# A change to a kernel

A Trainium2 kernel in raw Bass. Each change is traced through the code before it is run; then its result is given, and at the end why.

## The inputs

The reference program's inputs, by name, type and shape:

~~~text
L0_attn_hidden_states: float32 [2, 512, 256]
L0_attn_Wq: float32 [256, 256]
L0_attn_Wk: float32 [256, 256]
L0_attn_Wv: float32 [256, 256]
L0_attn_Wb: float32 [256, 16]
L0_attn_bb: float32 [16]
L0_attn_Wo: float32 [256, 256]
L0_ffn_gate_w: float32 [64, 256]
L0_ffn_w_gate: float32 [64, 96, 256]
L0_ffn_w_up: float32 [64, 96, 256]
L0_ffn_w_down: float32 [64, 256, 96]
L1_attn_Wq: float32 [256, 256]
L1_attn_bq: float32 [256]
L1_attn_Wk: float32 [256, 256]
L1_attn_bk: float32 [256]
L1_attn_Wv: float32 [256, 256]
L1_attn_bv: float32 [256]
L1_attn_Wo: float32 [256, 256]
L1_attn_bo: float32 [256]
L1_ffn_gate_w: float32 [8, 256]
L1_ffn_w1: float32 [8, 512, 256]
L1_ffn_w2: float32 [8, 256, 512]
L1_ffn_w3: float32 [8, 512, 256]
~~~

## The kernel

This version passes the check below. Parts that the changes do not touch are left out, as marked.

~~~python
from contextlib import ExitStack
import numpy as np
import concourse.bass as bass
from concourse import mybir
ALU = mybir.AluOpType
ACT = mybir.ActivationFunctionType
# ... lines 7 to 12 stand in the diff
NT = N // P
KT = D // P
T = 512
H, HD = 16, 16
GH = 8
NI = T // P
UNITS = (H // GH) * (N // T)
SLOTS = 6
KR = SLOTS * HD
PART_A = (0, 0, 1, 1, 0, 2)
PART_B = (0, 1, 0, 1, 2, 0)
SB = 16
LEVELS = (16, 32, 64)
SCALE = HD ** -0.5
# ... lines 27 to 33 stand in the diff
ROWAT = {3: 0, 2: 512, 0: 896, 1: 1024}
def build_kernel(nc, a, out, stop):
    with ExitStack() as ctx:
        def sb(name, shape, dt=F32):
            return ctx.enter_context(nc.sbuf_tensor(name, shape, dt))
        def sem(name):
            return ctx.enter_context(nc.semaphore(name))
        scores = ctx.enter_context(nc.psum_tensor("scores", [P, 2, 3 * 512], F32))
        misc = ctx.enter_context(nc.psum_tensor("misc", [P, 2, 512], F32))
        X = sb("X", [P, NT, D])
        xnT = sb("xnT", [P, KT, N])
        stats = sb("stats", [P, NT, 6])
        mv = sb("mv", [P, NT, 2])
# ... lines 47 to 51 left out
        identf = cf[:, 0:128]
# ... lines 53 to 56 left out
        iota8 = cf[:, 1411:1419]
        onesf = cf[:, 1419:1420]
# ... lines 59 to 64 left out
        triu = cb[:, 512:640]
        onesb = cb[:, 640:768]
# ... lines 67 to 71 left out
        s_out, s_zf = sem("stored"), sem("slots_zeroed")
        zero = sb("zero", [P, 1024])
        base0 = cf[:, 1548:1612]
        ones2 = cf[:, 1612:1676]
        NZ = E0 * CAP * D // (P * 1024)
        xbuf = nc.dram_tensor("expert_rows", [E0 * CAP, D], F32, kind="Internal").ap()
# ... lines 78 to 83 stand in the diff
            def link(ins):
                count[0] += 1
                ins.then_inc(s, 1)
                eng.wait_ge(s, count[0])
            return link
        def dve_norm(dve, link, l, xn):
            for t in range(NT):
                ins = nc.vector.bn_stats(stats[:, t, :], X[:, t, :])
# ... lines 92 to 97 left out
            for t in range(NT):
                nc.vector.tensor_scalar(xn[:, t, :], X[:, t, :], mv[:, t, 0:1], rstd[:, t:t + 1],
                                        ALU.subtract, ALU.mult).then_inc(s_xn, 1)
        def act_std(act, l):
            act.wait_ge(s_var, l + 1)
            nc.scalar.activation(std[:], mv[:, :, 1], ACT.Sqrt, bias=eps[:, 0:1]).then_inc(s_std, 1)
# ... lines 104 to 121 left out
        with ExitStack() as att:
            def sba(name, shape, dt=F32):
                return att.enter_context(nc.sbuf_tensor(name, shape, dt))
# ... lines 125 to 163 left out
            s_sa, s_sc, s_fd, s_fa = sem("rows_ready"), sem("scores_ready"), sem("maxima_taken"), sem("exps_done")
# ... lines 165 to 167 left out
            s_den, s_ng, s_gt, s_g = sem("denominators"), sem("g_ready"), sem("g_turned"), sem("g_in_blocks")
            s_ed, s_lb, s_y, s_ys, s_z, s_z2, s_xt, s_xr = (sem("diag_stored"), sem("blocks_loaded"), sem("blocks_inverted"),
# ... lines 170 to 190 left out
            with nc.Block() as block:
                @block.tensor
                def _(pe):
# ... lines 194 to 196 left out
                    for w in range(8):
                        mt, half, c = w // 4, w // 2 % 2, w % 2
# ... lines 199 to 412 left out
                def _(dve):
# ... lines 414 to 595 left out
                def _(act):
# ... lines 597 to 602 left out
                    def rows(u, c):
# ... lines 604 to 606 left out
                        nc.scalar.copy(mrow[:, c, :], misc[0:96, c, 0:64].bitcast(BF16)).then_inc(s_mr, 1)
                    def exps(u, c, h):
                        k = use(c, u) + h
                        act.wait_ge(s_sc, k + 1)
# ... lines 611 to 614 left out
                    def key_softmax(u):
# ... lines 616 to 620 left out
                        nc.scalar.copy(bankT[:], misc[:, 0, :]).then_inc(s_dc, 1)
                    def copy_outputs(u, hh):
# ... lines 623 to 625 left out
                        else:
                            act.wait_ge(s_dt, min(u + 2, UNITS))
                        nc.scalar.copy(bankT[:], misc[:, hh, :]).then_inc(s_oc, 1)
                    rows(0, 0)
                    rows(0, 1)
                    key_softmax(0)
                    for u in range(UNITS):
                        for z in range(NZ // UNITS):
# ... lines 634 to 639 stand in the diff
                        for it in range(NI):
                            if it:
                                act.wait_ge(s_s, 3 * u + it)
                                nc.scalar.copy(bankT[:, 0:256], misc[:, 0, 0:256]).then_inc(s_sn, 1)
                            act.wait_ge(s_us, 4 * u + it + 1)
                            nc.scalar.copy(bankT[:, 256:512], misc[:, 1, 0:256]).then_inc(s_un, 1)
                        if u + 1 < UNITS:
# ... lines 647 to 656 left out
                def _(pool):
# ... lines 658 to 689 left out
                def _(sp):
# ... lines 691 to 698 left out
                    def store_parts(w):
                        mt, half, c = w // 4, w // 2 % 2, w % 2
# ... lines 701 to 718 left out
                    for u in range(UNITS):
# ... lines 720 to 729 left out
                        if u:
                            sp.wait_ge(s_y, u)
# ... lines 732 to 734 left out
                        sp.wait_ge(s_y, u + 1)
# ... lines 736 to 738 left out
                        for x, (dst, zeroed, loaded) in enumerate(((XT, s_z, s_xt), (XR, s_z2, s_xr))):
# ... lines 740 to 745 left out
                        if 1 <= u < UNITS - 1:
                            load_stacks(u + 1)
                    if stop == 1:
                        sp.wait_ge(s_xw, NT)
                        sp.dma_start(out.rearrange("(t p) d -> p t d", p=P), X[:]).then_inc(s_out, 16)
# ... lines 751 to 756 stand in the diff
            xn = sbm("xn_moe", [P, NT, D])
            gate0 = sbm("gate0", [P, KT, E0])
            pr = sbm("probs", [P, NT, E0])
            sel = sbm("sel", [P, NT, E0])
            selb = sbm("selb", [P, NT, E0], BF16)
# ... lines 762 to 767 left out
            m8 = sbm("m8", [P, NT, K0])
            V8g = sbm("V8g", [P, NT, K0])
# ... lines 770 to 773 left out
            NB = 4
            xg = sbm("xg", [P, NB, 2, D])
            wgu = sbm("wgu", [P, NB, KT, 2 * F0])
            wd = sbm("wd", [F0, NB, D])
            xgT = sbm("xgT", [P, 2, KT, CAP])
            sg = sbm("sg", [F0, 2, CAP])
            hT = sbm("hT", [F0, 2, CAP])
            yb = sbm("yb", [P, NB, 2, D])
            NG = 16
            gb = sbm("gb", [P, NG, D])
            s_gw, s_lg, s_sub, s_ex = sem("gate_loaded"), sem("logits"), sem("logits_shifted"), sem("logits_exp")
            s_sel, s_rk, s_idx, s_sc0, s_w8 = (sem("selected"), sem("ranks"), sem("slots_ready"), sem("rows_scattered"),
                                              sem("weights_ready"))
            s_ld = [sem(f"expert_loaded{j}") for j in range(NB)]
            s_t, s_xt0, s_gu, s_sl = sem("rows_turned"), sem("rows_copied"), sem("gate_up"), sem("silu_done")
            s_h, s_y0, s_yv = sem("hidden_ready"), sem("down_done"), sem("down_copied")
            s_st = [sem(f"y_stored{j}") for j in range(NB)]
            s_gb = [sem(f"gathered{j}") for j in range(NG)]
            s_acc = sem("row_added")
# ... lines 793 to 798 left out
            with nc.Block() as block:
                @block.tensor
                def _(pe):
# ... lines 802 to 823 left out
                    def down(j, e, wait):
                        pe.wait_ge(s_h, e + 1)
                        if wait:
                            pe.wait_ge(s_yv, e - 1)
                        for t in range(2):
                            ins = nc.tensor.matmul(scores[:, j % 2, 512 + t * D:512 + (t + 1) * D],
                                                   hT[:, j % 2, t * P:(t + 1) * P], wd[:, j, :], start=True, stop=True)
                        ins.then_inc(s_y0, 1)
                    def body(i, first, last):
                        for j in range(NB):
                            e = NB * i + j
                            if not (last and j == NB - 1):
                                turn((j + 1) % NB, i + (j + 1) // NB)
                            pe.wait_ge(s_xt0, e + 1)
                            for g in range(2):
                                for k in range(KT):
                                    ins = nc.tensor.matmul(scores[0:F0, j % 2, g * CAP:(g + 1) * CAP],
                                                           wgu[:, j, k, g * F0:(g + 1) * F0], xgT[:, j % 2, k, :],
                                                           start=(k == 0), stop=(k == KT - 1))
                            ins.then_inc(s_gu, 1)
                            if not (first and j == 0):
                                down((j - 1) % NB, e - 1, not (first and j < 3))
# ... lines 846 to 849 left out
                def _(dve):
# ... lines 851 to 854 left out
                    bc = [P, NT, E0]
# ... lines 856 to 870 left out
                    rk = scores[:, 1, 0:512].rearrange("p (t e) -> p t e", e=E0)
# ... lines 872 to 893 left out
                    def copy_down(j, e, n):
                        dve.wait_ge(s_y0, e + 1)
                        if n is not None:
                            dve.wait_ge(s_st[j], n * 16)
                        nc.vector.tensor_copy(yb[:, j].rearrange("p t d -> p (t d)"),
                                              scores[:, j % 2, 512:1024]).then_inc(s_yv, 1)
                    def body(i, first, last):
                        for j in range(NB):
                            e = NB * i + j
                            dve.wait_ge(s_sl, e + 1)
                            nc.vector.tensor_tensor(hT[:, j % 2, :], sg[:, j % 2, :], scores[0:F0, j % 2, CAP:2 * CAP],
                                                    ALU.mult).then_inc(s_h, 1)
                            if j:
                                copy_down(j - 1, e - 1, None if first else i)
                            elif not first:
                                copy_down(NB - 1, e - 1, None if isinstance(i, int) and i == 1 else i - 1)
                    steps(dve.Fori, E0 // NB, body)
                    copy_down(NB - 1, E0 - 1, E0 // NB - 1)
                    for g in range(NT * K0):
                        k, t = g // NT, g % NT
                        dve.wait_ge(s_gb[g % NG], 16 * (g // NG + 1))
                        if g >= NT:
                            dve.wait_ge(s_acc, g - NT + 1)
                        nc.vector.scalar_tensor_tensor(out=X[:, t, :], in0=gb[:, g % NG, :], scalar=w8[:, t, k:k + 1],
                                                       in1=X[:, t, :], op0=ALU.mult, op1=ALU.add).then_inc(s_acc, 1)
                    dve.wait_ge(s_acc, NT * K0)
                @block.scalar
                def _(act):
                    act_std(act, 1)
# ... lines 923 to 928 stand in the diff
                    def body(i, first, last):
                        for j in range(NB):
                            e = NB * i + j
                            if not (last and j == NB - 1):
                                copy_rows(j + 1, e + 1)
                            act.wait_ge(s_gu, e + 1)
                            nc.scalar.activation(sg[:, j % 2, :], scores[0:F0, j % 2, 0:CAP], ACT.Silu).then_inc(s_sl, 1)
                    copy_rows(0, 0)
                    steps(act.Fori, E0 // NB, body)
                @block.gpsimd
                def _(pool):
                    pool.wait_ge(s_idx, 2)
                    pool.wait_ge(s_zf, 16 * NZ)
                    for t in range(NT):
                        for k in range(K0):
                            pool.indirect_dma_start(
                                out=xbuf, out_offset=bass.IndirectOffsetOnAxis(ap=isc[:, t, k:k + 1], axis=0),
                                in_=xn[:, t, :], in_offset=None, bounds_check=E0 * CAP - 1,
                                oob_is_err=False).then_inc(s_sc0, 16)
                    for j in range(NB):
                        pool.wait_ge(s_st[j], 16 * (E0 // NB))
                    for g in range(NT * K0):
                        k, t = g // NT, g % NT
                        if g >= NG:
                            pool.wait_ge(s_acc, g - NG + 1)
                        pool.indirect_dma_start(
                            out=gb[:, g % NG, :], out_offset=None, in_=ybuf,
                            in_offset=bass.IndirectOffsetOnAxis(ap=ig[:, t, k:k + 1], axis=0),
                            bounds_check=E0 * CAP - 1, oob_is_err=True).then_inc(s_gb[g % NG], 16)
                @block.sync
                def _(sp):
                    sp.dma_start(gate0[:], a["gate0"].rearrange("(k p) n -> p k n", p=P)).then_inc(s_gw, 16)
                    def load_weights(j, e):
                        sp.dma_start(wgu[:, j], a["wgu0"][e].rearrange("p (k n) -> p k n", k=KT)).then_inc(s_ld[j], 16)
                        sp.dma_start(wd[:, j], a["wd0"][e]).then_inc(s_ld[j], 16)
                    def load_rows(j, e):
                        sp.dma_start(xg[:, j], xb_v[e].rearrange("(t p) d -> p t d", p=P)).then_inc(s_ld[j], 16)
                    for e in range(3):
                        load_weights(e, e)
                    sp.wait_ge(s_sc0, 16 * NT * K0)
                    for e in range(3):
                        load_rows(e, e)
                    def body(i, first, last):
                        for j in range(NB):
                            e = NB * i + j
                            if not (first and j == 0):
                                sp.wait_ge(s_y0, e)
                            if not (last and j > 0):
                                load_weights((j + 3) % NB, e + 3)
                                load_rows((j + 3) % NB, e + 3)
                            if not (first and j == 0):
                                jj = (j - 1) % NB
                                sp.wait_ge(s_yv, e)
                                sp.dma_start(yb_v[e - 1].rearrange("(t p) d -> p t d", p=P), yb[:, jj]).then_inc(s_st[jj], 16)
                    steps(sp.Fori, E0 // NB, body)
                    sp.wait_ge(s_yv, E0)
                    sp.dma_start(yb_v[E0 - 1].rearrange("(t p) d -> p t d", p=P), yb[:, NB - 1]).then_inc(s_st[NB - 1], 16)
                    if stop == 2:
                        sp.wait_ge(s_acc, NT * K0)
                        sp.dma_start(out.rearrange("(t p) d -> p t d", p=P), X[:]).then_inc(s_out, 16)
                        sp.wait_ge(s_out, 16)
        if stop == 2:
            return
        with ExitStack() as lin:
# ... lines 993 to 1019 stand in the diff
                        sp.wait_ge(s_out, 16)
                @block.tensor
                def _(pe):
                    pe_transposes(pe, 3, xn, xn_ready(pe, 2))
                    pe.wait_ge(s_xnT, 16)
                    pe.wait_ge(s_lw, 16 * 8)
                    for w in range(4):
                        mt, half = w // 2, w % 2
                        if w >= 2:
                            pe.wait_ge(s_cx, w - 1)
                        for c in range(3):
                            for k in range(KT):
                                ins = nc.tensor.matmul(scores[:, w % 2, c * T:(c + 1) * T], w1[:, c, k, mt * P:(mt + 1) * P],
                                                       xnT[:, k, half * T:(half + 1) * T],
                                                       start=(k == 0), stop=(k == KT - 1))
                        ins.then_inc(s_pr, 1)
                    pe.wait_ge(s_cx, 4)
                    for t in range(NT):
                        if t >= 2:
                            pe.wait_ge(s_xl, t - 1)
                        for k in range(KT):
                            ins = nc.tensor.matmul(misc[:, t % 2, 0:D], ctxT[:, k, t * P:(t + 1) * P], w1[:, 3, k, :],
                                                   start=(k == 0), stop=(k == KT - 1))
                        ins.then_inc(s_oo, 1)
                @block.scalar
                def _(act):
                    act_std(act, 2)
                    act_transposes(act, 3)
                    for w in range(4):
                        mt, r = w // 2, w % 2
                        act.wait_ge(s_pr, w + 1)
                        for x, c in ((0, 0), (1, 2)):
                            ins = nc.scalar.activation(relu[:, r, x, :], scores[:, r, c * T:(c + 1) * T], ACT.Relu,
                                                       bias=bias[:, c, mt:mt + 1])
                        ins.then_inc(s_re, 1)
                        act.wait_ge(s_lo, w + 1)
                        nc.scalar.activation(low[:, r], low[:, r], ACT.Exp).then_inc(s_ph, 1)
                @block.vector
                def _(dve):
                    link = chain(dve, s_kvr)
                    dve_norm(dve, link, 2, xn)
                    dve.wait_ge(s_lw, 16 * 8)
                    for w in range(4):
                        mt, half, r = w // 2, w % 2, w % 2
# ... lines 1064 to 1067 left out
                        ins.then_inc(s_lo, 1)
                        dve.wait_ge(s_ph, w + 1)
                        link(nc.vector.tensor_tensor(relu[:, r], relu[:, r], low[:, r], ALU.add))
                        link(nc.vector.scalar_tensor_tensor(out=kv[:, r, :], in0=scores[:, r, T:2 * T],
                                                            scalar=bias[:, 1, mt:mt + 1], in1=relu[:, r, 0, :],
                                                            op0=ALU.add, op1=ALU.mult))
                        link(nc.vector.tensor_tensor_scan(cum[:, r, :], onesf.to_broadcast([P, T]), kv[:, r, :],
                                                          0.0, ALU.mult, ALU.add))
                        nc.vector.scalar_tensor_tensor(out=ctxT[:, mt, half * T:(half + 1) * T], in0=cum[:, r, :],
                                                       scalar=SCALE, in1=relu[:, r, 1, :], op0=ALU.mult,
                                                       op1=ALU.mult).then_inc(s_cx, 1)
                    link(nc.vector.tensor_tensor(X[:], X[:], bo[:].unsqueeze(1).to_broadcast([P, NT, D]), ALU.add))
                    for t in range(NT):
                        dve.wait_ge(s_oo, t + 1)
                        nc.vector.tensor_tensor(X[:, t, :], misc[:, t % 2, 0:D], X[:, t, :], ALU.add).then_inc(s_xl, 1)
                    dve.wait_ge(s_xl, NT)
        if stop == 3:
            return
# ... lines 1086 to 1127 stand in the diff
                def _(pe):
                    pe_transposes(pe, 4, xn, xn_ready(pe, 3))
                    pe.wait_ge(s_xnT, 20)
                    pe.wait_ge(s_gw, 16)
                    for t in range(NT):
                        for k in range(KT):
# ... lines 1134 to 1188 stand in the diff
                    link(nc.vector.tensor_reduce(mx[:], pr[:], AX.X, ALU.add))
                    link(nc.vector.reciprocal(mx[:], mx[:]))
                    link(nc.vector.tensor_tensor(pr[:], pr[:], mx[:].unsqueeze(2).to_broadcast(bc), ALU.mult))
                    for t in range(NT):
                        ins = nc.vector.max(m8[:, t, :], pr[:, t, :])
                    link(ins)
# ... lines 1195 to 1234 stand in the diff
    r = np.arange(P)
    half = HD // 2
    inv = (np.float32(1.0) / np.power(np.float32(10000.0), np.arange(half, dtype=np.float32) / np.float32(half))).astype(np.float32)
    ang = (np.arange(T, dtype=np.float32)[:, None] * inv[None, :]).astype(np.float32)
    cos, sin = np.cos(ang).astype(np.float32), np.sin(ang).astype(np.float32)
    d = r % HD
    C = cos[:, d % half].T
    S = np.where(d[:, None] < half, -1.0, 1.0) * sin[:, d % half].T
# ... lines 1243 to 1251 left out
    first = strict.copy()
    first[0, 0] = 0
# ... lines 1254 to 1287 left out
~~~

## The check

Each version is built for the chip and then run in the instruction-level simulator with its race detector on. The run must end, and the outputs must be finite and agree with the reference within bounds. A version can fail by a data race, a semaphore race, a deadlock, NaN or inf, wrong values, a read of memory that it has not written, or a refusal by the build. The simulator fills memory that was never written with NaN and refuses most reads of bytes that still belong to an earlier tile.

## Change 1, to the kernel above

~~~diff
--- before.py
+++ after.py
@@ -7,6 +7,7 @@
 F32 = mybir.dt.float32
 BF16 = mybir.dt.bfloat16
 U32 = mybir.dt.uint32
+I32 = mybir.dt.int32
 AX = mybir.AxisListType
 P = 128
 N, D = 1024, 256
@@ -27,7 +28,9 @@
 EPS = 1e-5
 E0, F0, K0 = 64, 96, 8
 CAP = 2 * N * K0 // E0
-E1, F1 = 8, 512
+E1, F1, K1 = 8, 512, 2
+FT = F1 // P
+TL = N * K1 // P + E1 - 1
 BIG = 32768.0
 OFF = {0: 0, 1: 512, 3: 896, 2: 1024}
 WIDE = 10 * P
@@ -78,6 +81,12 @@
         ybuf = nc.dram_tensor("expert_outputs", [E0 * CAP, D], F32, kind="Internal").ap()
         xb_v = xbuf.rearrange("(e n) d -> e n d", e=E0)
         yb_v = ybuf.rearrange("(e n) d -> e n d", e=E0)
+        xs = nc.dram_tensor("sorted_rows", [TL * P, D], F32, kind="Internal").ap()
+        ys = nc.dram_tensor("sorted_outputs", [TL * P, D], F32, kind="Internal").ap()
+        xs_v = xs.rearrange("(t p) d -> t p d", p=P)
+        ys_v = ys.rearrange("(t p) d -> t p d", p=P)
+        s_zf1, s_w1 = sem("sorted_rows_zeroed"), sem("ffn1_weights")
+        NZ1 = -(-TL // 4)
         xb_z = xbuf.rearrange("(z p n) d -> z p (n d)", z=NZ, p=P)
         def chain(eng, s):
             count = [0]
@@ -634,6 +643,10 @@
                             if u == 0 and z == 0:
                                 act.wait_ge(s_ones, 2)
                             act.dma_start(xb_z[u * (NZ // UNITS) + z], zero[:]).then_inc(s_zf, 16)
+                        for z in range(NZ1 if u + 1 == UNITS else 0):
+                            n = min(4, TL - 4 * z)
+                            act.dma_start(xs[4 * z * P:(4 * z + n) * P, :].rearrange("(p n) d -> p (n d)", n=n),
+                                          zero[:, 0:n * D]).then_inc(s_zf1, 16)
                         if u + 1 < UNITS:
                             rows(u + 1, 0)
                             rows(u + 1, 1)
@@ -751,6 +764,12 @@
                         sp.wait_ge(s_out, 16)
         if stop == 1:
             return
+        w13 = sb("w13", [P, E1, KT, 2 * F1])
+        w2 = sb("w2", [P, E1, FT, D])
+        w1 = sb("w_lin", [P, 4, KT, D])
+        bias = sb("bias_lin", [P, 3, KT])
+        bo = sb("bo", [P, D])
+        s_lw = sem("lin_weights")
         with ExitStack() as moe:
             def sbm(name, shape, dt=F32):
                 return moe.enter_context(nc.sbuf_tensor(name, shape, dt))
@@ -923,6 +942,15 @@
                     act_transposes(act, 2)
                     act.wait_ge(s_sub, 1)
                     nc.scalar.activation(pr[:], pr[:], ACT.Exp).then_inc(s_ex, 1)
+                    for i, name in enumerate(("wk1", "wv1", "wq1", "wo1")):
+                        act.dma_start(w1[:, i], a[name].rearrange("(k p) n -> p k n", p=P)).then_inc(s_lw, 16)
+                    for i, name in enumerate(("bk1", "bv1", "bq1")):
+                        act.dma_start(bias[:, i, :], a[name].rearrange("(k p) -> p k", p=P),
+                                     allow_slow_non_contiguous=True).then_inc(s_lw, 16)
+                    act.dma_start(bo[:], a["bo1"].partition_broadcast(P)).then_inc(s_lw, 16)
+                    for e in range(E1):
+                        act.dma_start(w13[:, e], a["w13"][e].rearrange("p (k n) -> p k n", k=KT)).then_inc(s_w1, 16)
+                        act.dma_start(w2[:, e], a["w2"][e].rearrange("p (k n) -> p k n", k=FT)).then_inc(s_w1, 16)
                     def copy_rows(j, e):
                         act.wait_ge(s_t, e + 1)
                         nc.scalar.copy(xgT[:, j % 2].rearrange("p k n -> p (k n)"), misc[:, j % 2, :]).then_inc(s_xt0, 1)
@@ -993,27 +1021,18 @@
             def sbl(name, shape, dt=F32):
                 return lin.enter_context(nc.sbuf_tensor(name, shape, dt))
             xn = sbl("xn_lin", [P, NT, D])
-            w1 = sbl("w_lin", [P, 4, KT, D])
-            bias = sbl("bias_lin", [P, 3, KT])
-            bo = sbl("bo", [P, D])
             low = sbl("low", [P, 2, 2, T])
             relu = sbl("relu", [P, 2, 2, T])
             kv = sbl("kv", [P, 2, T])
             cum = sbl("cum", [P, 2, T])
             ctxT = sbl("ctxT", [P, KT, N])
             s_re = sem("lin_relu")
-            s_lw, s_pr, s_lo, s_ph, s_cx, s_oo, s_xl, s_kvr = (
-                sem("lin_weights"), sem("lin_projected"), sem("lin_low"), sem("lin_phi"), sem("lin_context"),
+            s_pr, s_lo, s_ph, s_cx, s_oo, s_xl, s_kvr = (
+                sem("lin_projected"), sem("lin_low"), sem("lin_phi"), sem("lin_context"),
                 sem("lin_out"), sem("lin_added"), sem("lin_chain"))
             with nc.Block() as block:
                 @block.sync
                 def _(sp):
-                    for i, name in enumerate(("wk1", "wv1", "wq1", "wo1")):
-                        sp.dma_start(w1[:, i], a[name].rearrange("(k p) n -> p k n", p=P)).then_inc(s_lw, 16)
-                    for i, name in enumerate(("bk1", "bv1", "bq1")):
-                        sp.dma_start(bias[:, i, :], a[name].rearrange("(k p) -> p k", p=P),
-                                     allow_slow_non_contiguous=True).then_inc(s_lw, 16)
-                    sp.dma_start(bo[:], a["bo1"].partition_broadcast(P)).then_inc(s_lw, 16)
                     if stop == 3:
                         sp.wait_ge(s_xl, NT)
                         sp.dma_start(out.rearrange("(t p) d -> p t d", p=P), X[:]).then_inc(s_out, 16)
@@ -1086,42 +1105,83 @@
         with ExitStack() as ffn:
             def sbf(name, shape, dt=F32):
                 return ffn.enter_context(nc.sbuf_tensor(name, shape, dt))
-            FT = F1 // P
             xn = sbf("xn_ffn", [P, NT, D])
             gate1 = sbf("gate1", [P, KT, E1])
-            pr = sbf("probs1", [P, NT, E1])
+            bc = [P, NT, E1]
+            pr = sbf("probs1", bc)
             mx = sbf("mx1", [P, NT])
-            m8 = sbf("m81", [P, NT, E1])
-            i8 = sbf("i81", [P, NT, E1], U32)
-            f8 = sbf("f81", [P, NT, E1])
-            wt = sbf("wt1", [P, NT, 2])
+            m8 = sbf("m81", bc)
+            i8 = sbf("i81", bc, U32)
+            f8 = sbf("f81", bc)
             den2 = sbf("den2", [P, NT])
-            one = sbf("one1", [P, 2, NT, E1])
-            comb = sbf("comb1", [P, NT, E1])
-            w13 = sbf("w13", [P, 2, KT, 2 * F1])
-            w2 = sbf("w2", [P, 2, FT, D])
-            sg = sbf("sg1", [P, 2, T])
-            hT = sbf("hT1", [P, 2, FT, N])
+            wt = sbf("wt1", [P, NT, K1])
+            one = sbf("one1", [P, K1, NT, E1])
+            selb = sbf("selb1", bc, BF16)
+            cnt = sbf("counts1", [P, E1])
+            over = sbf("over1", [P, E1, E1])
+            tiles = sbf("tiles1", [P, E1])
+            ends = sbf("ends1", [P, E1])
+            first_slot = sbf("first_slot1", [P, E1])
+            past = sbf("past1", [1, TL, E1])
+            owner_f = sbf("owner_f", [1, TL])
+            owner = sbf("owner", [1, TL], I32)
+            pos = sbf("pos1", bc)
+            at_k = sbf("at_k1", [P, K1, NT, E1])
+            slot_f = sbf("slot_f1", [P, K1, NT])
+            slots = sbf("slots1", [P, K1, NT], U32)
+            xg = sbf("xg1", [P, 2, D])
+            xgT = sbf("xgT1", [P, 2, KT, P])
+            sg = sbf("sg1", [P, 2, F1])
+            hid = sbf("hid1", [P, 2, F1])
+            hT = sbf("hT1", [P, 2, F1])
+            yb = sbf("yb1", [P, 2, D])
+            gb = sbf("gb1", [P, K1 * NT, D])
             s_gw, s_lg, s_sub, s_ex = sem("gate1_loaded"), sem("logits1"), sem("shifted1"), sem("exp1")
-            s_lnk = sem("chain1")
-            s_ld = [sem("ffn_loaded0"), sem("ffn_loaded1")]
-            s_gu, s_sl, s_h, s_y, s_acc, s_cmb = (sem("gate_up1"), sem("silu1"), sem("hidden1"), sem("down1"),
-                                                  sem("added1"), sem("combine1"))
-            IT = 2 * FT
+            s_lnk, s_sel, s_rk = sem("chain1"), sem("selected1"), sem("ranks1")
+            s_own, s_sl1, s_sc = sem("owners_ready"), sem("slots1_ready"), sem("rows_scattered1")
+            s_ld = [sem("rows_loaded0"), sem("rows_loaded1")]
+            s_xt, s_xc, s_g, s_u = sem("rows_turned1"), sem("rows_copied1"), sem("gate1_done"), sem("up1_done")
+            s_sl, s_h, s_th, s_hc = sem("silu1"), sem("hidden1"), sem("hidden_turned1"), sem("hidden_copied1")
+            s_y, s_yc = sem("down1"), sem("down1_copied")
+            s_st = [sem("y1_stored0"), sem("y1_stored1")]
+            s_gb = [sem(f"gathered1_{t}") for t in range(NT)]
+            s_acc = sem("added1")
+            def pairs_of_tiles(fori, body):
+                body(0, 0)
+                body(1, 1)
+                body(2, 0)
+                body(3, 1)
+                with fori(2, TL // 2) as i:
+                    body(2 * i, 0)
+                    body(2 * i + 1, 1)
+                body(TL - 1, (TL - 1) % 2)
             with nc.Block() as block:
                 @block.sync
                 def _(sp):
                     sp.dma_start(gate1[:], a["gate1"].rearrange("(k p) n -> p k n", p=P)).then_inc(s_gw, 16)
-                    def load(j, e):
-                        sp.dma_start(w13[:, j], a["w13"][e].rearrange("p (k n) -> p k n", k=KT)).then_inc(s_ld[j], 16)
-                        sp.dma_start(w2[:, j], a["w2"][e].rearrange("p (k n) -> p k n", k=FT)).then_inc(s_ld[j], 16)
+                    def load(t, j):
+                        sp.dma_start(xg[:, j, :], xs_v[t]).then_inc(s_ld[j], 16)
+                    def store(t, j):
+                        sp.wait_ge(s_yc, t + 1)
+                        sp.dma_start(ys_v[t], yb[:, j, :]).then_inc(s_st[j], 16)
+                    sp.wait_ge(s_sc, 16 * K1 * NT)
                     load(0, 0)
                     load(1, 1)
-                    with sp.Fori(0, E1 // 2 - 1) as i:
-                        for j in range(2):
-                            sp.wait_ge(s_y, (2 * i + j + 1) * NT)
-                            load(j, 2 * i + j + 2)
-                    sp.wait_ge(s_acc, NT * E1)
+                    def body(t, j):
+                        if not (isinstance(t, int) and t + 2 >= TL):
+                            sp.wait_ge(s_xt, t + 1)
+                            load(t + 2, j)
+                        if not (isinstance(t, int) and t == 0):
+                            store(t - 1, 1 - j)
+                    for t in range(4):
+                        body(t, t % 2)
+                    with sp.Fori(2, TL // 2 - 1) as i:
+                        body(2 * i, 0)
+                        body(2 * i + 1, 1)
+                    for t in range(TL - 3, TL):
+                        body(t, t % 2)
+                    store(TL - 1, (TL - 1) % 2)
+                    sp.wait_ge(s_acc, NT * K1)
                     sp.dma_start(out.rearrange("(t p) d -> p t d", p=P), X[:]).then_inc(s_out, 16)
                     sp.wait_ge(s_out, 16)
                 @block.tensor
@@ -1134,55 +1194,95 @@
                             ins = nc.tensor.matmul(misc[:, 0, t * E1:(t + 1) * E1], xnT[:, k, t * P:(t + 1) * P],
                                                    gate1[:, k, :], start=(k == 0), stop=(k == KT - 1))
                     ins.then_inc(s_lg, 1)
-                    pe.wait_ge(s_cmb, 1)
-                    def gate_up(j, i, first):
-                        pe.wait_ge(s_ld[j], (i + 1) * 32)
-                        for q in range(IT):
-                            ft, half = q // 2, q % 2
-                            if not (first and q < 2):
-                                pe.wait_ge(s_h, (2 * i + j) * IT + q - 1)
-                            for g in range(2):
-                                for k in range(KT):
-                                    c = g * F1 + ft * P
-                                    ins = nc.tensor.matmul(scores[:, q % 2, g * T:(g + 1) * T], w13[:, j, k, c:c + P],
-                                                           xnT[:, k, half * T:(half + 1) * T],
-                                                           start=(k == 0), stop=(k == KT - 1))
-                            ins.then_inc(s_gu, 1)
-                    def down(j, e, first):
-                        pe.wait_ge(s_h, (e + 1) * IT)
-                        for t in range(NT):
-                            if not (first and t < 2):
-                                pe.wait_ge(s_acc, e * NT + t - 1)
-                            for f in range(FT):
-                                ins = nc.tensor.matmul(misc[:, t % 2, 0:D], hT[:, j, f, t * P:(t + 1) * P],
-                                                       w2[:, j, f, :], start=(f == 0), stop=(f == FT - 1))
-                            ins.then_inc(s_y, 1)
-                    gate_up(0, 0, True)
-                    gate_up(1, 0, False)
-                    down(0, 0, True)
-                    with pe.Fori(1, E1 // 2) as i:
-                        gate_up(0, i, False)
-                        down(1, 2 * i - 1, False)
-                        gate_up(1, i, False)
-                        down(0, 2 * i, False)
-                    down(1, E1 - 1, False)
+                    pe.wait_ge(s_sel, 1)
+                    for q in range(NT):
+                        nc.tensor.matmul(scores[:, 0, T:T + E1], onesb, selb[:, q, :], start=(q == 0), stop=(q == NT - 1))
+                    for t in range(NT):
+                        for q in range(t + 1):
+                            ins = nc.tensor.matmul(scores[:, 0, t * E1:(t + 1) * E1], triu if q == t else onesb,
+                                                   selb[:, q, :], start=(q == 0), stop=(q == t))
+                    ins.then_inc(s_rk, 1)
+                    pe.wait_ge(s_own, 1)
+                    pe.wait_ge(s_sl1, 1)
+                    pe.wait_ge(s_w1, 16 * 2 * E1)
+                    def turn_x(t, j):
+                        if isinstance(t, int):
+                            pe.wait_ge(s_ld[j], 16 * (t // 2 + 1))
+                        else:
+                            pe.wait_ge(s_ld[j], 8 * (t - j) + 16)
+                        if not (isinstance(t, int) and t == 0):
+                            pe.wait_ge(s_xc, t)
+                        for k in range(KT):
+                            ins = nc.tensor.transpose(misc[:, 1, k * P:(k + 1) * P], xg[:, j, k * P:(k + 1) * P], identf)
+                        ins.then_inc(s_xt, 1)
+                    def project(t, j, e, g, s):
+                        for k in range(KT):
+                            ins = nc.tensor.matmul(scores[:, j, g * F1:(g + 1) * F1], xgT[:, j, k, :],
+                                                   w13[:, bass.ds(e, 1), k, g * F1:(g + 1) * F1].rearrange("p e n -> p (e n)"),
+                                                   start=(k == 0), stop=(k == KT - 1))
+                        ins.then_inc(s, 1)
+                    def turn_h(t, j):
+                        pe.wait_ge(s_h, t + 1)
+                        if not (isinstance(t, int) and t < 2):
+                            pe.wait_ge(s_hc, t - 1)
+                        for f in range(FT):
+                            ins = nc.tensor.transpose(scores[:, j, 2 * F1 + f * P:2 * F1 + (f + 1) * P],
+                                                      hid[:, j, f * P:(f + 1) * P], identf)
+                        ins.then_inc(s_th, 1)
+                    def down(t, j, e):
+                        pe.wait_ge(s_hc, t + 1)
+                        if not (isinstance(t, int) and t == 0):
+                            pe.wait_ge(s_yc, t)
+                        for f in range(FT):
+                            ins = nc.tensor.matmul(misc[:, 0, 0:D], hT[:, j, f * P:(f + 1) * P],
+                                                   w2[:, bass.ds(e, 1), f, :].rearrange("p e n -> p (e n)"),
+                                                   start=(f == 0), stop=(f == FT - 1))
+                        ins.then_inc(s_y, 1)
+                    def expert(t):
+                        return pe.value_load(owner[0:1, bass.ds(t, 1)], min_val=0, max_val=E1 - 1)
+                    def body(t, j):
+                        if not (isinstance(t, int) and t + 1 == TL):
+                            turn_x(t + 1, 1 - j)
+                        pe.wait_ge(s_xc, t + 1)
+                        if not (isinstance(t, int) and t < 2):
+                            pe.wait_ge(s_sl, t - 1)
+                        e = expert(t)
+                        project(t, j, e, 0, s_g)
+                        if not (isinstance(t, int) and t == 0):
+                            turn_h(t - 1, 1 - j)
+                        project(t, j, e, 1, s_u)
+                        if not (isinstance(t, int) and t == 0):
+                            down(t - 1, 1 - j, expert(t - 1))
+                    turn_x(0, 0)
+                    pairs_of_tiles(pe.Fori, body)
+                    turn_h(TL - 1, (TL - 1) % 2)
+                    down(TL - 1, (TL - 1) % 2, expert(TL - 1))
                 @block.scalar
                 def _(act):
                     act_std(act, 3)
                     act_transposes(act, 4)
                     act.wait_ge(s_sub, 1)
                     nc.scalar.activation(pr[:], pr[:], ACT.Exp).then_inc(s_ex, 1)
-                    with act.Fori(0, E1) as e:
-                        for q in range(IT):
-                            act.wait_ge(s_gu, e * IT + q + 1)
-                            nc.scalar.activation(sg[:, q % 2, :], scores[:, q % 2, 0:T], ACT.Silu).then_inc(s_sl, 1)
+                    def copy_x(t, j):
+                        act.wait_ge(s_xt, t + 1)
+                        if not (isinstance(t, int) and t < 2):
+                            act.wait_ge(s_u, t - 1)
+                        nc.scalar.copy(xgT[:, j].rearrange("p k n -> p (k n)"), misc[:, 1, 0:KT * P]).then_inc(s_xc, 1)
+                    def body(t, j):
+                        if not (isinstance(t, int) and t + 1 == TL):
+                            copy_x(t + 1, 1 - j)
+                        act.wait_ge(s_g, t + 1)
+                        if not (isinstance(t, int) and t < 2):
+                            act.wait_ge(s_h, t - 1)
+                        nc.scalar.activation(sg[:, j, :], scores[:, j, 0:F1], ACT.Silu).then_inc(s_sl, 1)
+                    copy_x(0, 0)
+                    pairs_of_tiles(act.Fori, body)
                 @block.vector
                 def _(dve):
                     link = chain(dve, s_lnk)
                     dve_norm(dve, link, 3, xn)
                     dve.wait_ge(s_lg, 1)
                     lg = misc[:, 0, 0:NT * E1].rearrange("p (t e) -> p t e", e=E1)
-                    bc = [P, NT, E1]
                     link(nc.vector.tensor_reduce(mx[:], lg, AX.X, ALU.max))
                     nc.vector.tensor_tensor(pr[:], lg, mx[:].unsqueeze(2).to_broadcast(bc), ALU.subtract).then_inc(s_sub, 1)
                     dve.wait_ge(s_ex, 1)
@@ -1195,40 +1295,82 @@
                     for t in range(NT):
                         ins = nc.vector.max_index(i8[:, t, :], m8[:, t, :], pr[:, t, :])
                     link(ins)
-                    nc.vector.tensor_copy(f8[:], i8[:])
+                    link(nc.vector.tensor_copy(f8[:], i8[:]))
+                    for k in range(K1):
+                        ins = nc.vector.tensor_tensor(one[:, k], iota8.unsqueeze(1).to_broadcast(bc),
+                                                      f8[:, :, k].unsqueeze(2).to_broadcast(bc), ALU.is_equal)
+                    link(ins)
+                    nc.vector.tensor_tensor(selb[:], one[:, 0], one[:, 1], ALU.add).then_inc(s_sel, 1)
                     link(nc.vector.tensor_tensor(den2[:], m8[:, :, 0], m8[:, :, 1], ALU.add))
                     link(nc.vector.reciprocal(den2[:], den2[:]))
-                    link(nc.vector.tensor_tensor(wt[:], m8[:, :, 0:2], den2[:].unsqueeze(2).to_broadcast([P, NT, 2]), ALU.mult))
-                    for t in range(NT):
-                        for k in range(2):
-                            ins = nc.vector.tensor_scalar(one[:, k, t, :], iota8, f8[:, t, k:k + 1], wt[:, t, k:k + 1],
-                                                          ALU.is_equal, ALU.mult)
+                    link(nc.vector.tensor_tensor(wt[:], m8[:, :, 0:K1], den2[:].unsqueeze(2).to_broadcast([P, NT, K1]), ALU.mult))
+                    dve.wait_ge(s_rk, 1)
+                    steps_of = base0[:, 0:E1]
+                    sq = [P, E1, E1]
+                    link(nc.vector.tensor_scalar(cnt[:], scores[:, 0, T:T + E1], float(CAP // P), None, ALU.mult))
+                    link(nc.vector.tensor_tensor(over[:], cnt[:].unsqueeze(2).to_broadcast(sq),
+                                                 steps_of.unsqueeze(1).to_broadcast(sq), ALU.is_gt))
+                    link(nc.vector.tensor_reduce(tiles[:], over[:], AX.X, ALU.add))
+                    link(nc.vector.tensor_tensor_scan(ends[:], onesf.to_broadcast([P, E1]), tiles[:], 0.0, ALU.mult, ALU.add))
+                    link(nc.vector.tensor_tensor(first_slot[:], ends[:], tiles[:], ALU.subtract))
+                    link(nc.vector.tensor_scalar(first_slot[:], first_slot[:], float(P), -1.0, ALU.mult, ALU.add))
+                    rk = scores[:, 0, 0:NT * E1].rearrange("p (t e) -> p t e", e=E1)
+                    link(nc.vector.tensor_tensor(pos[:], rk, first_slot[:].unsqueeze(1).to_broadcast(bc), ALU.add))
+                    for k in range(K1):
+                        ins = nc.vector.tensor_tensor(at_k[:, k], pos[:], one[:, k], ALU.mult)
                     link(ins)
-                    nc.vector.tensor_tensor(comb[:], one[:, 0], one[:, 1], ALU.add).then_inc(s_cmb, 1)
-                    dve.wait_ge(s_cmb, 1)
-                    def hidden(j, e):
-                        for q in range(IT):
-                            ft, half = q // 2, q % 2
-                            dve.wait_ge(s_sl, e * IT + q + 1)
-                            nc.vector.tensor_tensor(hT[:, j, ft, half * T:(half + 1) * T], sg[:, q % 2, :],
-                                                    scores[:, q % 2, T:2 * T], ALU.mult).then_inc(s_h, 1)
-                    def add(e, first):
+                    link(nc.vector.tensor_reduce(slot_f[:], at_k[:], AX.X, ALU.add))
+                    nc.vector.tensor_copy(slots[:], slot_f[:]).then_inc(s_sl1, 1)
+                    link(nc.vector.tensor_scalar(cnt[:], ends[:], float(CAP), None, ALU.mult))
+                    tq = [1, TL, E1]
+                    link(nc.vector.tensor_tensor(past[:], base0[0:1, 0:TL].unsqueeze(2).to_broadcast(tq),
+                                                 cnt[0:1, :].unsqueeze(1).to_broadcast(tq), ALU.is_ge))
+                    link(nc.vector.tensor_reduce(owner_f[:], past[:], AX.X, ALU.add))
+                    nc.vector.tensor_scalar(owner[:], owner_f[:], float(E1 - 1), None, ALU.min).then_inc(s_own, 1)
+                    def copy_h(t, j):
+                        dve.wait_ge(s_th, t + 1)
+                        nc.vector.tensor_copy(hT[:, j, :], scores[:, j, 2 * F1:3 * F1]).then_inc(s_hc, 1)
+                    def copy_y(t, j):
+                        dve.wait_ge(s_y, t + 1)
+                        if not (isinstance(t, int) and t < 2):
+                            dve.wait_ge(s_st[j], 16 * (t // 2) if isinstance(t, int) else 8 * (t - j))
+                        nc.vector.tensor_copy(yb[:, j, :], misc[:, 0, 0:D]).then_inc(s_yc, 1)
+                    def body(t, j):
+                        if not (isinstance(t, int) and t == 0):
+                            copy_h(t - 1, 1 - j)
+                        dve.wait_ge(s_sl, t + 1)
+                        dve.wait_ge(s_u, t + 1)
+                        nc.vector.tensor_tensor(hid[:, j, :], sg[:, j, :], scores[:, j, F1:2 * F1], ALU.mult).then_inc(s_h, 1)
+                        if not (isinstance(t, int) and t == 0):
+                            copy_y(t - 1, 1 - j)
+                    pairs_of_tiles(dve.Fori, body)
+                    copy_h(TL - 1, (TL - 1) % 2)
+                    copy_y(TL - 1, (TL - 1) % 2)
+                    for k in range(K1):
                         for t in range(NT):
-                            dve.wait_ge(s_y, e * NT + t + 1)
-                            if not first:
-                                dve.wait_ge(s_acc, (e - 1) * NT + t + 1)
-                            nc.vector.scalar_tensor_tensor(out=X[:, t, :], in0=misc[:, t % 2, 0:D],
-                                                           scalar=comb[:, t, bass.ds(e, 1)], in1=X[:, t, :],
-                                                           op0=ALU.mult, op1=ALU.add).then_inc(s_acc, 1)
-                    hidden(0, 0)
-                    hidden(1, 1)
-                    add(0, True)
-                    with dve.Fori(1, E1 // 2) as i:
-                        hidden(0, 2 * i)
-                        add(2 * i - 1, False)
-                        hidden(1, 2 * i + 1)
-                        add(2 * i, False)
-                    add(E1 - 1, False)
+                            dve.wait_ge(s_gb[t], 16 * (k + 1))
+                            if k:
+                                dve.wait_ge(s_acc, t + 1)
+                            nc.vector.scalar_tensor_tensor(out=X[:, t, :], in0=gb[:, k * NT + t, :], scalar=wt[:, t, k:k + 1],
+                                                           in1=X[:, t, :], op0=ALU.mult, op1=ALU.add).then_inc(s_acc, 1)
+                @block.gpsimd
+                def _(pool):
+                    pool.wait_ge(s_sl1, 1)
+                    pool.wait_ge(s_zf1, 16 * NZ1)
+                    for k in range(K1):
+                        for t in range(NT):
+                            pool.indirect_dma_start(
+                                out=xs, out_offset=bass.IndirectOffsetOnAxis(ap=slots[:, k, t:t + 1], axis=0),
+                                in_=xn[:, t, :], in_offset=None, bounds_check=TL * P - 1,
+                                oob_is_err=True).then_inc(s_sc, 16)
+                    pool.wait_ge(s_st[0], 16 * ((TL + 1) // 2))
+                    pool.wait_ge(s_st[1], 16 * (TL // 2))
+                    for k in range(K1):
+                        for t in range(NT):
+                            pool.indirect_dma_start(
+                                out=gb[:, k * NT + t, :], out_offset=None, in_=ys,
+                                in_offset=bass.IndirectOffsetOnAxis(ap=slots[:, k, t:t + 1], axis=0),
+                                bounds_check=TL * P - 1, oob_is_err=True).then_inc(s_gb[t], 16)
 _INS = ['L0_attn_hidden_states']
 STOP = 0
 def shape_constants():
~~~

### Trace

1. Hunks in order.
 - Constants: `I32`, `K1 = 2`, `FT = 4`, `TL = 1024*2/128 + 7 = 23`.
 - DRAM `xs`, `ys` of 2944 rows each; `s_zf1`, `s_w1`; `NZ1 = 6`.
 - Attention ScalarE queue: zero fill of `xs`.
 - Outside the MoE scope: `w13`, `w2`, `w1`, `bias`, `bo`, `s_lw`, all loaded from the ScalarE queue of the MoE block.
 - Linear block: its allocations and loads go.
 - FFN: sorted tiles replace the dense expert loop. New SBUF tiles, a device-read `owner`, pipelines on four engines, indirect scatter and gather, and `s_gb[t]`.

2. Zero fill. `z` = 0..4 has `n = 4`, covering rows 512z to 512z+511. `z = 5` has `n = min(4, 3) = 3`, rows 2560 to 2943. The source is `zero[:, 0:n*D]`, at most 1024 columns, matching its shape. Six increments reach 96, and gpsimd waits `16 * NZ1 = 96` before scattering. Padding rows are therefore written before they are loaded.

3. Space. New persistent bytes per partition: 65536 + 32768 + 8192 + 24 + 1024 = 107544. Printed MoE tiles: 8192+512+2048+2048+1024+256+256+8192+6144+4096+4096+2048+2048+8192+16384 = 65536. The printed base is about 28976 (`X`, `xnT`, `stats`, `mv`, `zero`, used width of `cf` and `cb`). That is 202056 against about 212,800 usable. The tiles in the omitted lines decide the remaining bytes, about 10,750, so this total cannot be formed; a risk stays open.

4. Are the moved weights there before use? `s_lw` gets 4 + 3 + 1 = 8 DMAs, and TensorE and VectorE wait 128. `s_w1` gets 16 DMAs, and TensorE waits `16 * 2 * E1 = 256` before any `w13` or `w2` read. Each wait needs the full total, so no subset can meet it. The storage follows the attention Block, whose scope is closed. This closes.

5. Routing. `one`, `selb`, `wt` follow linked predecessors. TensorE waits `s_sel`, puts counts in `scores[:, 0, 512:520]` (bank 1) and ranks in columns 0:64 (bank 0). Groups run one after another, each completed before the next starts. With `base0[e] = 256e`, `cnt*2 > 256k` gives ceil(count/128) tiles; the count is at most 1024, so eight steps suffice. `base0` contents are set in omitted lines. `ends` is at most 23. `owner` counts `t >= ends`, clamped to 7. `slot_f` has shape [P,2,8], as its reduction gives. `cnt` is rewritten after its linked reader.

6. Does the first project overwrite live routing data? TensorE waits `s_own` and `s_sl1`, which follow all VectorE reads of the ranks, counts and logits. Closed by those two waits.

7. Loop cover. `pairs_of_tiles` does 0..3, then i = 2..10 for tiles 4..21, then 22 on buffer 0. Sync does 0..3, i = 2..9 for 4..19, then 20..22, with the last load at `t = 20` for tile 22, and a final store(22). Stores to `s_st[0]` number 12, to `s_st[1]` 11. These match `(TL + 1)//2` and `TL//2`.

8. Input ring. Load 0,1 precede the loop; load(t+2) waits `s_xt >= t+1`, so `xg[j]` has been consumed and its previous increment completed. At tile 4, `16*(4//2 + 1) = 48`, the third load. Tile 5 gives 8*4+16 = 48 too. `turn_x` waits `s_xc >= t` before rewriting misc bank 1. No overlap remains.

9. Compute ring at tile 4. `project(4, g=0)` waits `s_sl >= 3`, so silu(2) has released bank 0. `turn_h(3)` waits `s_h >= 4`, which also frees bank 1 before the second project, and `s_hc >= 2` frees the transpose bank. `down(3)` waits `s_hc >= 4`, `s_yc >= 3`. `copy_x(5)` waits `s_u >= 4`; silu(4) waits `s_h >= 3`. `hid[0]` is safe since copy_h(2) already saw `s_th >= 3`. `hT` is safe since copy_y(t-1) precedes copy_h(t) on VectorE.

10. Can this ring deadlock? hid(t-1) needs silu(t-1) and project(t-1, g=1), both issued before PE's turn_h(t-1). copy_h(t-1) needs that turn, and down(t-1) follows. Store(t-2) needs copy_y(t-2) and a turn already issued. The last body skips turn_x and the tail drains h and y of 22. No cycle.

11. Legality. Project has a 128x128 stationary operand and 512 fp32 columns in one bank; down has 256 columns. GpSimd has no PSUM operand. `value_load` follows `s_own`. Output reuse: at tile 4, copy_y waits `s_st[0] >= 32`, stores 0 and 2. At tile 3 the value is 16, store 1. These hold.

12. Scatter and gather. Scatter waits `s_sl1`, downstream of the norm through logits; Sync waits `16*2*8 = 256` on `s_sc`, the full count. The gather waits for all stores. It then issues `k = 0`, t = 0..7, followed by `k = 1`, t = 0..7, with `.then_inc(s_gb[t], 16)` and no wait between. So gather (0,t) and gather (1,t) are in flight together on one semaphore.

13. Is that intermediate wait sound? VectorE does `dve.wait_ge(s_gb[t], 16 * (k + 1))`, so at `k = 0`, `t = 0` it wants 16 and then reads `gb[:, 0, :]`. The final value is 32, coming from 16 engine increments per gather. The Trainium skill's page "DMA: Bandwidth & Descriptors" says engines finish independently and that two DMAs in flight sharing one semaphore can satisfy the earlier wait with the later one's increments. For example, 14 increments from (0,0) plus 2 from (1,0) make 16 while part of slot 0 is unwritten. Seven other gathers lie between them on the queue, but queue order is not completion order.

14. Does something else order the pair? The older MoE gather also reuses semaphores, but there gpsimd runs `pool.wait_ge(s_acc, g - NG + 1)` before reissuing on the same one. The FFN gather has no `s_acc` wait. VectorE's `s_acc >= t+1` wait only orders additions into `X`. At `k = 1` the wait of 32 is complete; the fault lies in the eight waits of 16. The separate `gb` slots prevent overwriting, but not this mix of increments.

15. Forecast. The compute rings, counts and weight movement close. The shared `s_gb[t]` remains: different increments can meet the wait for 16. The possible data race on `gb` follows from that same wait. Residual doubt is the unformed MoE space total and how strictly same-queue gathers are judged. A semaphore race is expected first.

Verdict before the run: it fails with a semaphore race (chance of passing: 30 in 100).

### Result

The version failed with a semaphore race.

~~~text
SemaphoreRace: DVE (I-9036) waits for semaphore $244 gathered1_0 >= 16, which can be met by Pool (I-9131) (incremented it to 16) and also by Pool (I-9155) (incremented it to 32): on hardware the wait may pass after either.
~~~

## Trying a fix

Steps 12 to 14 found this fault. The wait of DVE I-9036 on $244 gathered1_0 is the k = 0, t = 0 wait for 16. Pool I-9131 is gather (0,0), reaching 16; Pool I-9155 is gather (1,0), reaching 32, issued without waiting for that DVE wait.

~~~diff
--- before.py
+++ after.py
@@ -1368,4 +1368,6 @@
                     for k in range(K1):
                         for t in range(NT):
+                            if k:
+                                pool.wait_ge(s_acc, t + 1)
                             pool.indirect_dma_start(
                                 out=gb[:, k * NT + t, :], out_offset=None, in_=ys,
~~~

The addition that raises `s_acc` to t + 1 follows the VectorE wait for 16 on `s_gb[t]`, so gather (1,t) is now ordered after that wait, for all eight semaphores. All k = 0 gathers are issued before the first new wait, so no cycle forms. No semaphore or space is added, which matters with $244 already in use. What remains is a second fault or wrong values that the race report hid. Chance of passing: 87 in 100.

The patched version passed the check.

The run confirms that the added `pool.wait_ge(s_acc, t + 1)` closes the fault at all eight `s_gb[t]`, and that no second fault was hidden behind it; the patched version was not run on a chip. It is a real cure, with more order than separate semaphores would need: gather (1,t) now starts only after addition (0,t), though it has its own `gb` slot. The overlap of the `k = 1` gathers with their `k = 0` partners is given up. The printed code shows no other place to mend.

## Why change 1 failed

The message names the two increments that can meet the wait, and the Trainium skill's page "DMA: Bandwidth & Descriptors" gives the rule: with two DMAs in flight on one semaphore, the later one's engine increments can fill the earlier wait. Before the change the FFN had no gathers. The result on a chip could be wrong: the page reports stale partitions seen on trn2 in one test program with this pattern, and here `gb` could be read before it fully lands.

The trace in hindsight. The forecast before the first run was right. Step 13 decided it, with step 14 showing that the `s_acc` wait of the MoE gather has no counterpart here; both hold. The space total left open in step 3 is settled by the result: the build went through, and the patched version keeps the same allocations. Step 5 rested on left-out lines for the contents of `base0`; the patched version's agreement with the reference supports its reading. The `gb` race named in step 15 is a consequence of the same wait, and the patched version does not have it.

To carry over. When a change issues several gathers ahead of their consumer, check for each semaphore that every increment which a wait does not count is ordered after that wait, or after the increments that the wait counts; separate destination slots give neither order.
